# A change to a kernel

A Trainium2 kernel in raw Bass. Each change is traced through the code before it is run; then its result is given, and at the end why.

## The inputs

The reference program's inputs, by name, type and shape:

~~~text
L0_attn_x: float32 [4, 2048, 256]
L0_attn_weight_qkv: float32 [256, 768]
L0_attn_out_w: float32 [256, 256]
L0_attn_out_b: float32 [256]
L0_ffn_W_r: float32 [256, 256]
L0_ffn_W_k: float32 [256, 256]
L0_ffn_W_v: float32 [256, 256]
L0_ffn_mu_r: float32 [256]
L0_ffn_mu_k: float32 [256]
~~~

## The kernel

This version passes the check below. Parts that the changes do not touch are left out, as marked.

~~~python
from contextlib import ExitStack
import concourse.bass as bass
from concourse import mybir
F32 = mybir.dt.float32
F32R = mybir.dt.float32r
F16 = mybir.dt.float16
ALU = mybir.AluOpType
ACT = mybir.ActivationFunctionType
P = 128
BLK = 512
EPS = 1e-5
def sandwich(nc, x, w_qkv, out_w, out_b, w_r, w_k, w_v, mu_r, mu_k, out):
    NB, N, D = x.shape
    LOW = D // 4
    HALVES = D // P
    NJ = N // BLK
    NT = BLK // P
    NC = N // BLK
    NKT = N // P
# ... lines 20 to 25 left out
    xb = x.rearrange("b (j t p) d -> b j p t d", p=P, t=NT)
    ob = out.rearrange("b (j t p) d -> b j p t d", p=P, t=NT)
    ctx = ExitStack()
    with ctx:
# ... lines 30 to 35 left out
        ident = sb("ident", [P, P])
        QK, OUT, KEY, REC, VAL = range(5)
        wt_hi = sb("wt_hi", [P, 5, HALVES, D], F32R)
        wt_lo = sb("wt_lo", [P, 5, HALVES, D], F32R)
        w_half = sb("w_half", [P, 3 * D], F16)
        bias_row = sb("bias_row", [P, D])
        mu = sb("mu", [P, 2, HALVES])
        one_minus_mu = sb("one_minus_mu", [P, 2, HALVES])
        minus_half = sb("minus_half", [P, NT])
        eps = sb("eps", [P, NT])
        zeros = sb("zeros", [P, NT])
# ... lines 47 to 59 left out
        probs = sb("probs", [P, NT, N])
# ... lines 61 to 69 left out
        x_res = sb("x_res", [P, NT, D])
        res = sb("res", [P, NT, D])
        att = sb("att", [P, NT, D])
        gate = sb("gate", [P, NT, D])
        st = sb("st", [P, NT, 6])
        mv = sb("mv", [P, NT, 2])
        var_eps = sb("var_eps", [P, NT])
        rstd = sb("rstd", [P, NT])
        minus_mean = sb("minus_mean", [P, NT])
        shift = sb("shift", [P, NT])
        gst = sb("gst", [P, NT, 6])
        gmv = sb("gmv", [P, NT, 2])
        gvar_eps = sb("gvar_eps", [P, NT])
        grstd = sb("grstd", [P, NT])
        gminus_mean = sb("gminus_mean", [P, NT])
        gshift = sb("gshift", [P, NT])
        xt = sb("xt", [P, HALVES, BLK + 1])
        tmp = sb("tmp", [P, 2, HALVES, BLK])
        mixed = sb("mixed", [P, 2, HALVES, BLK])
        xm_hi = sb("xm_hi", [P, 2, HALVES, BLK], F32R)
        xm_lo = sb("xm_lo", [P, 2, HALVES, BLK], F32R)
        yk_hi = sb("yk_hi", [P, HALVES, BLK], F32R)
        yk_lo = sb("yk_lo", [P, HALVES, BLK], F32R)
        S = [bank(f"S{i}") for i in range(4)]
        T = S
        Y = [bank(f"Y{i}") for i in range(HALVES)]
        M = [bank(f"M{i}") for i in range(2)]
        def f32(ap):
            return ap.bitcast(F32)
        def pair(ap):
            return ap.rearrange("p (t d) -> p t d", t=2)
# ... lines 101 to 114 left out
        pv_done = sem("pv_done"); y_hi_made = sem("y_hi_made"); y_lo_made = sem("y_lo_made")
        sum_made = sem("sum_made"); inv_made = sem("inv_made"); o_done = sem("o_done"); att_made = sem("att_made")
        res_in = sem("res_in"); stored = sem("stored")
        stats = sem("stats"); moments = sem("moments"); eps_added = sem("eps_added"); mean_turned = sem("mean_turned")
        rstd_made = sem("rstd_made"); shift_made = sem("shift_made")
        att_normed = sem("att_normed"); res_made = sem("res_made"); mix_in_made = sem("mix_in_made")
        mix_in_turned = sem("mix_in_turned"); xt_made = sem("xt_made"); carried = sem("carried")
        prev_part = sem("prev_part"); mixed_made = sem("mixed_made"); xm_hi_made = sem("xm_hi_made")
        xm_lo_made = sem("xm_lo_made")
        key_done = sem("key_done"); relu_made = sem("relu_made"); sq_made = sem("sq_made"); sq_hi_made = sem("sq_hi_made")
        sq_lo_made = sem("sq_lo_made")
        rec_done = sem("rec_done"); rec_exp = sem("rec_exp"); rec_plus = sem("rec_plus"); rec_made = sem("rec_made")
        val_done = sem("val_done"); gated_made = sem("gated_made")
        g_stats = sem("g_stats"); g_moments = sem("g_moments"); g_eps_added = sem("g_eps_added")
        g_mean_turned = sem("g_mean_turned"); g_rstd_made = sem("g_rstd_made"); g_shift_made = sem("g_shift_made")
        g_normed = sem("g_normed"); out_made = sem("out_made")
        waited = sem("waited")
        EXPS = NT + 1
        stage_qkv = [probs[:, 0, h * 3 * D:(h + 1) * 3 * D] for h in range(HALVES)]
        stage_w = probs[:, 1, :].rearrange("p (w h c) -> p w h c", w=4, h=HALVES)
        STAGED = (out_w, w_k, w_r, w_v)
# ... lines 136 to 141 stand in the diff
            def load_x(b, i):
                n = x_in[i]
                sp.dma_start(xin[:, i, :, 0:LOW], xb[b, i, :, :, D - LOW:D]).then_inc(n, 16)
# ... lines 145 to 153 stand in the diff
            sp.dma_start(stage_qkv[0][LOW:P, :], w_qkv[0:LOW, :]).then_inc(qkv_in, 16)
            sp.dma_start(stage_qkv[1], w_qkv[LOW:D - LOW, :]).then_inc(qkv_in, 16)
            load_x(0, 0)
            load_x(0, 1)
            for i, w in enumerate(STAGED):
                sp.dma_start(stage_w[:, i], w.rearrange("(h p) c -> p h c", p=P)).then_inc(w_in, 16)
            for i in range(2, NJ):
                load_x(0, i)
            sp.dma_start(bias_row[:, :], out_b.rearrange("(a n) -> a n", a=1).broadcast_to([P, D])).then_inc(vec_in, 16)
            for i, m in enumerate((mu_r, mu_k)):
                for h in range(HALVES):
                    sp.dma_start(mu[:, i, h:h + 1], m[h * P:(h + 1) * P].rearrange("(p a) -> p a", a=1)).then_inc(vec_in, 16)
            sp.dma_start(x_res[:, :, :], xb[0, 0]).then_inc(res_in, 16)
            with sp.Fori(0, NB - 1) as b:
                sp.wait_ge(x_turned, (b + 1) * NJ)
                sp.wait_ge(v_lo_made, (b + 1) * NJ)
                for i in range(NJ):
                    load_x(b + 1, i)
                with sp.Fori(0, NJ - 1) as j:
                    block_io(b * NJ + j, (b, j), (b, j + 1))
# ... lines 174 to 181 stand in the diff
            pool.memset(minus_half[:, :], -0.5).then_inc(consts_made, 1)
            pool.memset(eps[:, :], EPS).then_inc(consts_made, 1)
            pool.memset(zeros[:, :], 0.0).then_inc(consts_made, 1)
            pool.wait_ge(ident_zero, 1)
            pool.affine_select(out=ident[:, :], in_=ident[:, :], compare_op=ALU.not_equal, fill=1.0, base=0,
                               pattern=[[-1, P]], channel_multiplier=1).then_inc(ident_made, 1)
            pool.wait_ge(consts_made, 3)
            def rsqrt(p, i):
                n = p * 2 + i
                pool.wait_ge(moments, (n + 1) * NT)
                pool.tensor_tensor(var_eps[:, :], mv[:, :, 1], eps[:, :], ALU.add).then_inc(eps_added, 1)
                if i == 0:
                    pool.tensor_tensor(minus_mean[:, :], zeros[:, :], mv[:, :, 0], ALU.subtract).then_inc(mean_turned, 1)
                pool.wait_ge(eps_added, n + 1)
                pool.tensor_tensor(rstd[:, :], var_eps[:, :], minus_half[:, :], ALU.pow).then_inc(rstd_made, 1)
                if i == 0:
                    pool.wait_ge(rstd_made, n + 1)
                    pool.wait_ge(mean_turned, p + 1)
                    pool.tensor_tensor(shift[:, :], minus_mean[:, :], rstd[:, :], ALU.mult).then_inc(shift_made, 1)
            def gate_rsqrt(p):
                pool.wait_ge(g_moments, (p + 1) * NT)
                pool.tensor_tensor(gvar_eps[:, :], gmv[:, :, 1], eps[:, :], ALU.add).then_inc(g_eps_added, 1)
                pool.tensor_tensor(gminus_mean[:, :], zeros[:, :], gmv[:, :, 0], ALU.subtract).then_inc(g_mean_turned, 1)
                pool.wait_ge(g_eps_added, p + 1)
                pool.tensor_tensor(grstd[:, :], gvar_eps[:, :], minus_half[:, :], ALU.pow).then_inc(g_rstd_made, 1)
                pool.wait_ge(g_rstd_made, p + 1)
                pool.wait_ge(g_mean_turned, p + 1)
                pool.tensor_tensor(gshift[:, :], gminus_mean[:, :], grstd[:, :], ALU.mult).then_inc(g_shift_made, 1)
            def pre_rsqrt(n, i):
                pool.wait_ge(pre_moments, (n + 1) * NT)
                pool.tensor_tensor(pvar_eps[:, i, :], pmv[:, i, :, 1], eps[:, :], ALU.add).then_inc(pre_eps, 1)
                pool.wait_ge(pre_eps, n + 1)
                pool.tensor_tensor(prstd[:, i, :], pvar_eps[:, i, :], minus_half[:, :], ALU.pow).then_inc(pre_rstd, 1)
            def split_low(p, i):
                for h in range(HALVES):
                    pool.wait_ge(xm_hi_made, p * 4 + 2 * i + h + 1)
                    pool.tensor_tensor(xm_lo[:, i, h, :], mixed[:, i, h, :], f32(xm_hi[:, i, h, :]),
                                       ALU.subtract).then_inc(xm_lo_made, 1)
            def values_low(b, blocks):
                for i in blocks:
                    tiles = slice(i * NT, (i + 1) * NT)
# ... lines 223 to 225 left out
            def finish(p):
                gate_rsqrt(p)
                for t in range(NT):
                    pool.wait_ge(g_normed, p * NT + t + 1)
                    pool.tensor_tensor(gate[:, t, :], gate[:, t, :], res[:, t, :], ALU.add).then_inc(out_made, 1)
# ... lines 231 to 237 left out
            def score_stage(g, post, older, first):
                if older:
                    finish(g - 2)
                if first is not None:
                    values_low(first, range(0, NJ // 2))
                if post:
                    add_attention(g - 1)
                if first is not None:
                    values_low(first, range(NJ // 2, NJ))
            def carry(p, next_first):
                if next_first:
                    pool.memset(xt[:, :, 0:1], 0.0).then_inc(carried, 1)
                else:
                    pool.tensor_copy(xt[:, :, 0:1], xt[:, :, BLK:BLK + 1]).then_inc(carried, 1)
            def value_stage(g, post, next_x, next_first):
                p = g - 1
                if next_x is not None:
                    pre_rsqrt(next_x[0] * NJ + next_x[1], next_x[1])
                if post:
                    split_low(p, 0)
                if next_x is not None:
                    pre_rsqrt(next_x[0] * NJ + next_x[1] + 1, next_x[1] + 1)
                if post:
                    split_low(p, 1)
                    carry(p, next_first)
                    for m in range(HALVES):
                        pool.wait_ge(sq_made, p * 2 + m + 1)
                        pool.wait_ge(sq_hi_made, p * 2 + m + 1)
                        pool.tensor_tensor(yk_lo[:, m, :], mixed[:, 1, m, :], f32(yk_hi[:, m, :]),
                                           ALU.subtract).then_inc(sq_lo_made, 1)
            for i in range(NJ):
                pre_rsqrt(i, i)
            pool.memset(xt[:, :, 0:1], 0.0).then_inc(carried, 1)
            score_stage(0, False, False, 0)
            value_stage(0, False, None, False)
            score_stage(1, True, False, None)
            value_stage(1, True, None, False)
            with pool.Fori(0, NB - 1) as b:
                for j in range(2, NJ):
                    score_stage(b * NJ + j, True, True, None)
                    value_stage(b * NJ + j, True, (b + 1, (j - 2) * XPER), False)
                score_stage(b * NJ + NJ, True, True, b + 1)
                value_stage(b * NJ + NJ, True, None, True)
                score_stage(b * NJ + NJ + 1, True, True, None)
                value_stage(b * NJ + NJ + 1, True, None, False)
# ... lines 283 to 291 stand in the diff
                return act.activation(out_, in_, ACT.Copy)
            def round_low(n, i, again=True):
                act.wait_ge(pre_normed, (n + 1) * NT)
                if again:
                    act.wait_ge(xn_made, n)
                copy(x_half[:, :, :], xin[:, i, :, 0:P]).then_inc(x_half_made, 1)
                act.wait_ge(x_half_made, n + 1)
                copy(xin[:, i, :, 0:P], x_half[:, :, :]).then_inc(xn_made, 1)
            def x_out_low(n, i, banks):
                act.wait_ge(x_turned, n + 1)
                copy(xt_low[:, i * BLK:(i + 1) * BLK], banks[0][:, :]).then_inc(xt_low_made, 1)
            def x_out_high(i, banks):
                copy(xt_hi[:, i * BLK:(i + 1) * BLK], banks[1][:, :]).then_inc(xt_hi_made, 1)
            def x_out(n, i, banks):
                x_out_low(n, i, banks)
                x_out_high(i, banks)
            def query_out(g, m, banks):
                act.wait_ge(q_done, g * HALVES + m + 1)
                copy(q_hi[:, m, :], banks[m][:, :]).then_inc(q_hi_made, 1)
# ... lines 311 to 313 left out
            def attention_out(p):
                act.wait_ge(pv_done, (p + 1) * NKT)
                for m in range(HALVES):
                    copy(yk_hi[:, m, :], Y[m][:, :]).then_inc(y_hi_made, 1)
# ... lines 318 to 327 left out
            def gate_norm(p):
                act.wait_ge(g_shift_made, p + 1)
                for t in range(NT):
                    act.activation(gate[:, t, :], gate[:, t, :], ACT.Identity, bias=gshift[:, t:t + 1],
                                   scale=grstd[:, t:t + 1]).then_inc(g_normed, 1)
            def attention_norm(p):
                act.wait_ge(shift_made, p + 1)
                for t in range(NT):
                    act.activation(att[:, t, :], att[:, t, :], ACT.Identity, bias=shift[:, t:t + 1],
                                   scale=rstd[:, t:t + 1]).then_inc(att_normed, 1)
            def before(p, i):
                for h in range(HALVES):
                    act.wait_ge(xt_made, p * 2 + h + 1)
                    act.activation(tmp[:, i, h, :], xt[:, h, 0:BLK], ACT.Copy,
                                   scale=one_minus_mu[:, i, h:h + 1]).then_inc(prev_part, 1)
            def split_high(p, i):
                for h in range(HALVES):
                    act.wait_ge(mixed_made, p * 4 + 2 * i + h + 1)
                    copy(xm_hi[:, i, h, :], mixed[:, i, h, :]).then_inc(xm_hi_made, 1)
            def mix_in_out(p):
                act.wait_ge(carried, p + 1)
                for h in range(HALVES):
                    act.wait_ge(mix_in_turned, p * 2 + h + 1)
                    copy(xt[:, h, 1:BLK + 1], M[h][:, :]).then_inc(xt_made, 1)
            def relu(p):
                act.wait_ge(mixed_made, p * 4 + 4)
                for m in range(HALVES):
                    act.wait_ge(key_done, p * 2 + m + 1)
                    act.activation(tmp[:, 1, m, :], M[m][:, :], ACT.Relu).then_inc(relu_made, 1)
            def squares(p):
                act.wait_ge(xm_lo_made, p * 4 + 4)
                for m in range(HALVES):
                    act.wait_ge(relu_made, p * 2 + m + 1)
                    act.activation(mixed[:, 1, m, :], tmp[:, 1, m, :], ACT.Square).then_inc(sq_made, 1)
                    act.activation(yk_hi[:, m, :], tmp[:, 1, m, :], ACT.Square).then_inc(sq_hi_made, 1)
            def receptance(p):
                for i in range(2):
                    act.wait_ge(rec_done, p * 2 + i + 1)
                    act.activation(tmp[:, 0, i, :], M[i][:, :], ACT.Exp, scale=-1.0).then_inc(rec_exp, 1)
            def score_stage(g, post, older, first):
                if post and first is None:
                    attention_out(g - 1)
                if first is not None:
                    x_out(first * NJ + 2, 2, Y)
                    x_out(first * NJ + 3, 3, M)
                if older:
                    gate_norm(g - 2)
                if first is not None:
                    for i in range(NJ):
                        copy(v_hi[:, i * NT:(i + 1) * NT, :], xin[:, i, :, :]).then_inc(v_hi_made, 1)
                for t in range(NT - 1):
                    if post and t == 1:
                        attention_norm(g - 1)
                    row_exp(g, t)
                softmax_exp(g, NT - 1, slice(0, BLK), part_sum[:, 0:1])
# ... lines 383 to 423 left out
            copy(w_half[:, :], stage_qkv[0]).then_inc(w_half_made, 1)
            act.wait_ge(w_half_made, 1)
            copy(stage_qkv[0], w_half[:, :]).then_inc(w_rounded, 1)
            def weight_turned(i):
                act.wait_ge(w_turned, i + 1)
                copy(turned_w[:, i], pair(W_BANKS[i][:, :])).then_inc(w_copied, 1)
            def weight_high(w, bank):
                copy(wt_hi[:, w], pair(bank[:, :])).then_inc(w_hi_made, 1)
# ... lines 432 to 448 left out
            score_stage(0, False, False, 0)
            value_stage(0, False, None, True)
            score_stage(1, True, False, None)
            act.wait_ge(mu_made, 1)
            value_stage(1, True, None, True)
            with act.Fori(0, NB - 1) as b:
                for j in range(2, NJ):
                    score_stage(b * NJ + j, True, True, None)
                    value_stage(b * NJ + j, True, (b + 1, (j - 2) * XPER), j + 1 < NJ, b + 1 if j + 1 == NJ else None)
                next_batch(b + 1)
                score_stage(b * NJ + NJ, True, True, b + 1)
                value_stage(b * NJ + NJ, True, None, True)
                score_stage(b * NJ + NJ + 1, True, True, None)
                value_stage(b * NJ + NJ + 1, True, None, True)
# ... lines 463 to 481 stand in the diff
                return dve.tensor_tensor(out_lo, psum, f32(hi), ALU.subtract)
            def pre_stat(b, i):
                dve.wait_ge(x_in[i], (b + 1) * 48)
                for t in range(NT):
                    dve.bn_stats(pst[:, i, t, :], xin[:, i, t, :]).then_inc(pre_stats, 1)
                dve.wait_ge(pre_stats, (b * NJ + i + 1) * NT)
                dve.sem_inc(waited, 1)
                for t in range(NT):
                    dve.bn_aggr(pmv[:, i, t, :], pst[:, i, t, :]).then_inc(pre_moments, 1)
            def pre_norm(b, i):
                dve.wait_ge(pre_rstd, b * NJ + i + 1)
                for t in range(NT):
                    o = xin[:, i, t, :]
                    dve.tensor_scalar(o, o, pmv[:, i, t, 0:1], prstd[:, i, t:t + 1],
                                      ALU.subtract, ALU.mult).then_inc(pre_normed, 1)
            def x_low(n, i, banks):
                cols = slice(i * BLK, (i + 1) * BLK)
                dve.wait_ge(xt_hi_made, n + 1)
                low_part(xt_lo[:, cols], banks[1][:, :], xt_hi[:, cols]).then_inc(xt_lo_made, 1)
            def queries_low(g, banks):
                for m in range(HALVES):
                    dve.wait_ge(q_hi_made, g * HALVES + m + 1)
                    low_part(q_lo[:, m, :], banks[m][:, :], q_hi[:, m, :]).then_inc(q_lo_made, 1)
# ... lines 505 to 518 left out
            def attention_low(p):
                for m in range(HALVES):
                    dve.wait_ge(y_hi_made, p * 2 + m + 1)
                    low_part(yk_lo[:, m, :], Y[m][:, :], yk_hi[:, m, :]).then_inc(y_lo_made, 1)
# ... lines 523 to 528 left out
            def attention(p, t):
                dve.wait_ge(o_done, p * 2 + t // 2 + 1)
                dve.wait_ge(inv_made, p + 1)
                dve.scalar_tensor_tensor(out=att[:, t, :], in0=M[t // 2][:, (t % 2) * D:(t % 2 + 1) * D],
                                         scalar=inv_sum[:, t:t + 1], in1=bias_row[:, :],
                                         op0=ALU.mult, op1=ALU.add).then_inc(att_made, 1)
            def tile_moments(p, i):
                dve.wait_ge(stats, (p * 2 + i + 1) * NT)
                dve.sem_inc(waited, 1)
                for t in range(NT):
                    dve.bn_aggr(mv[:, t, :], st[:, t, :]).then_inc(moments, 1)
            def attention_stat(p, t):
                dve.wait_ge(att_made, p * NT + t + 1)
                dve.bn_stats(st[:, t, :], att[:, t, :]).then_inc(stats, 1)
            def res_stat(p, t):
                dve.wait_ge(res_made, p * NT + t + 1)
                dve.bn_stats(st[:, t, :], res[:, t, :]).then_inc(stats, 1)
            def mix_in(p):
                dve.wait_ge(rstd_made, p * 2 + 2)
                for t in range(NT):
                    dve.tensor_scalar(att[:, t, :], res[:, t, :], mv[:, t, 0:1], rstd[:, t:t + 1],
                                      ALU.subtract, ALU.mult).then_inc(mix_in_made, 1)
            def mixes(p, i):
                for h in range(HALVES):
                    dve.wait_ge(prev_part, p * 4 + 2 * i + h + 1)
                    dve.scalar_tensor_tensor(out=mixed[:, i, h, :], in0=xt[:, h, 1:BLK + 1], scalar=mu[:, i, h:h + 1],
                                             in1=tmp[:, i, h, :], op0=ALU.mult, op1=ALU.add).then_inc(mixed_made, 1)
            def one_plus(p):
                for i in range(2):
                    dve.wait_ge(rec_exp, p * 2 + i + 1)
                    dve.tensor_scalar(tmp[:, 0, i, :], tmp[:, 0, i, :], 1.0, None, ALU.add).then_inc(rec_plus, 1)
            def sigmoid(p, t):
                i, cols = t // 2, slice((t % 2) * D, (t % 2 + 1) * D)
                dve.wait_ge(rec_plus, p * 2 + i + 1)
                dve.reciprocal(tmp[:, 0, i, cols], tmp[:, 0, i, cols]).then_inc(rec_made, 1)
            def gated(p, older):
                for i in range(2):
                    dve.wait_ge(val_done, p * 2 + i + 1)
                    dve.wait_ge(rec_made, p * NT + 2 * i + 2)
                    if older:
                        dve.wait_ge(stored, p * 16)
                    dve.tensor_tensor(gate[:, 2 * i:2 * i + 2, :], pair(M[i][:, :]), pair(tmp[:, 0, i, :]),
                                      ALU.mult).then_inc(gated_made, 1)
            def gated_stats(p):
                for t in range(NT):
                    dve.wait_ge(gated_made, p * 2 + t // 2 + 1)
                    dve.bn_stats(gst[:, t, :], gate[:, t, :]).then_inc(g_stats, 1)
                dve.wait_ge(g_stats, (p + 1) * NT)
                dve.sem_inc(waited, 1)
                for t in range(NT):
                    dve.bn_aggr(gmv[:, t, :], gst[:, t, :]).then_inc(g_moments, 1)
# ... lines 580 to 615 left out
            def value_stage(g, post, older, next_x, next_query, next_b=None):
# ... lines 617 to 645 left out
            def weight_low(i):
                w, src = ((QK, QK_BANK), *zip((KEY, REC, VAL), W_BANKS[4:]), (OUT, OUT_BANK))[i]
                dve.wait_ge(w_hi_made, i + 1)
                low_part(wt_lo[:, w], pair(src[:, :]), wt_hi[:, w]).then_inc(w_lo_made, 1)
# ... lines 650 to 665 left out
            dve.tensor_scalar(one_minus_mu[:, :, :], mu[:, :, :], -1.0, 1.0, ALU.mult, ALU.add).then_inc(mu_made, 1)
            score_stage(0, False, False, 0)
            value_stage(0, False, False, None, True)
            score_stage(1, True, False, None)
            value_stage(1, True, False, None, True)
            with dve.Fori(0, NB - 1) as b:
                for j in range(2, NJ):
                    score_stage(b * NJ + j, True, True, None)
                    value_stage(b * NJ + j, True, True, (b + 1, (j - 2) * XPER), j + 1 < NJ,
                                b + 1 if j + 1 == NJ else None)
                next_batch(b + 1)
                score_stage(b * NJ + NJ, True, True, b + 1)
                value_stage(b * NJ + NJ, True, True, None, True)
                score_stage(b * NJ + NJ + 1, True, True, None)
                value_stage(b * NJ + NJ + 1, True, True, None, True)
# ... lines 681 to 705 stand in the diff
                pe.matmul(out_, a_hi, b_hi, start=start, stop=False)
                pe.matmul(out_, a_hi, b_lo, start=False, stop=False)
                return pe.matmul(out_, a_lo, b_hi, start=False, stop=stop)
            def two(out_, a_hi, a_lo, b, start, stop):
                pe.matmul(out_, a_hi, b, start=start, stop=False)
                return pe.matmul(out_, a_lo, b, start=False, stop=stop)
            def turn_x(n, i, banks):
                pe.wait_ge(xn_made, n + 1)
                for t in range(NT):
                    for band in range(HALVES):
                        mm = pe.transpose(banks[band][:, t * P:(t + 1) * P],
                                          xin[:, i, t, band * P:(band + 1) * P], ident[:, :])
                mm.then_inc(x_turned, 1)
            def queries(j, banks):
                tokens = bass.ds(j * BLK, BLK)
                for m in range(HALVES):
                    cols = slice(m * P, (m + 1) * P)
# ... lines 723 to 725 left out
            def next_batch(b):
                pe.wait_ge(xt_low_made, b * NJ + 1)
                pe.wait_ge(xt_lo_made, b * NJ + 1)
                pe.wait_ge(gated_made, (b * NJ - 1) * 2)
                queries(0, M)
                turn_x(b * NJ + 1, 1, S[2:])
            def scores(g, u):
# ... lines 733 to 735 left out
                rows, cols = slice(t * P, (t + 1) * P), slice(c * BLK, (c + 1) * BLK)
# ... lines 737 to 739 left out
            def turn_probs(g, kt):
# ... lines 741 to 744 left out
                for t in range(NT):
                    mm = pe.transpose(T[kt % 4][:, t * P:(t + 1) * P], probs[:, t, kt * P:(kt + 1) * P], ident[:, :])
                mm.then_inc(p_turned, 1)
            def by_rows(a_hi, a_lo, w, done):
                for t in range(NT):
                    rows = slice(t * P, (t + 1) * P)
                    for h in range(HALVES):
                        mm = three(M[t // 2][:, (t % 2) * D:(t % 2 + 1) * D], a_hi[:, h, rows], a_lo[:, h, rows],
# ... lines 753 to 755 left out
            def project_out(p):
                pe.wait_ge(y_lo_made, p * 2 + 2)
                by_rows(yk_hi, yk_lo, OUT, o_done)
            def turn_mix_in(p):
                pe.wait_ge(mix_in_made, p * NT + NT)
                for h in range(HALVES):
                    for t in range(NT):
                        mm = pe.transpose(M[h][:, t * P:(t + 1) * P], att[:, t, h * P:(h + 1) * P], ident[:, :])
                    mm.then_inc(mix_in_turned, 1)
            def mix_keys(p):
                pe.wait_ge(xm_lo_made, p * 4 + 4)
                pe.wait_ge(rec_exp, p * 2 + 2)
                for m in range(HALVES):
                    cols = slice(m * P, (m + 1) * P)
                    for h in range(HALVES):
                        mm = three(M[m][:, :], wt_hi[:, KEY, h, cols], wt_lo[:, KEY, h, cols], xm_hi[:, 1, h, :],
                                   xm_lo[:, 1, h, :], h == 0, h == HALVES - 1)
                    mm.then_inc(key_done, 1)
            def receptance(p):
                pe.wait_ge(xm_lo_made, p * 4 + 2)
                by_rows(xm_hi[:, 0], xm_lo[:, 0], REC, rec_done)
            def mix_values(p):
                pe.wait_ge(sq_lo_made, p * 2 + 2)
                by_rows(yk_hi, yk_lo, VAL, val_done)
            def score_stage(g, post, first, next_query, next_b=None):
                p = g - 1
                pe.wait_ge(q_lo_made, (g + 1) * HALVES)
                for u in range(UNITS):
                    if first is not None and 1 <= u < NC:
                        pe.wait_ge(xt_low_made, first * NJ + u + 1)
                        pe.wait_ge(xt_lo_made, first * NJ + u + 1)
                    scores(g, u)
                    if first is not None:
                        if u == 0:
                            if post:
                                pe.wait_ge(y_lo_made, p * 2 + 2)
                            turn_x(first * NJ + 2, 2, Y)
                        if u == 1:
                            turn_x(first * NJ + 3, 3, M)
                    if post and u == (2 if first is None else 3):
                        project_out(p)
                if next_query is not None:
                    queries(next_query, M)
                if next_b is not None:
                    turn_x(next_b * NJ, 0, M)
            def value_stage(g, post, first, next_query, next_b=None):
# ... lines 802 to 834 left out
            def turn_weight(i):
                for h in range(HALVES):
                    for e in range(HALVES):
                        mm = pe.transpose(W_BANKS[i][:, h * D + e * P:h * D + (e + 1) * P],
                                          sources[i][e][:, h * P:(h + 1) * P], ident[:, :])
                mm.then_inc(w_turned, 1)
            def multiply_weights(a, b, to):
                pe.wait_ge(w_copied, b + 1)
                for e in range(HALVES):
                    for h in range(HALVES):
                        mm = pe.matmul(to[:, e * D:(e + 1) * D], turned_w[:, a, h, e * P:(e + 1) * P],
                                       turned_w[:, b, h, :], start=h == 0, stop=h == HALVES - 1)
                mm.then_inc(w_multiplied, 1)
# ... lines 848 to 862 left out
            value_stage(0, False, 0, 1)
            score_stage(1, True, None, 2)
            value_stage(1, True, None, 2)
            with pe.Fori(0, NB - 1) as b:
                for j in range(2, NJ):
                    following = j + 1 if j + 1 < NJ else None
                    next_b = b + 1 if following is None else None
                    score_stage(b * NJ + j, True, None, following, next_b)
                    value_stage(b * NJ + j, True, None, following, next_b)
                next_batch(b + 1)
                score_stage(b * NJ + NJ, True, b + 1, 1)
                value_stage(b * NJ + NJ, True, b + 1, 1)
                score_stage(b * NJ + NJ + 1, True, None, 2)
                value_stage(b * NJ + NJ + 1, True, None, 2)
            for j in range(2, NJ):
# ... lines 878 to 889 stand in the diff
    import numpy as np
    import concourse.bacc as bacc
    from concourse.bass_utils import run_bass_kernel_spmd
    nc = bacc.Bacc("TRN2", target_bir_lowering=False, num_devices=1)
    arrays, args = {}, []
    for name in _INS:
        a = np.ascontiguousarray(inputs[name])
        arrays[f"in_{name}"] = a
        args.append(nc.dram_tensor(f"in_{name}", a.shape, mybir.dt.from_np(a.dtype), kind="ExternalInput").ap())
    shape = arrays["in_L0_attn_x"].shape
    out = nc.dram_tensor("out_x", shape, F32, kind="ExternalOutput").ap()
    sandwich(nc, *args, out)
    r = run_bass_kernel_spmd(nc, [arrays], core_ids=[0])
    return r.results[0]["out_x"]
~~~

## The check

Each version is built for the chip and then run in the instruction-level simulator with its race detector on. The run must end, and the outputs must be finite and agree with the reference within bounds. A version can fail by a data race, a semaphore race, a deadlock, NaN or inf, wrong values, a read of memory that it has not written, or a refusal by the build. The simulator fills memory that was never written with NaN and refuses most reads of bytes that still belong to an earlier tile. The race detector takes semaphore waits and drains, with what follows from them, as order. Queue order serves between TensorE's matmuls and transposes, except in the row-tile case below; on another engine it does not order a compute instruction's write after an earlier compute instruction's read, whatever the distance. It also counts as data races, when nothing orders them, two engines on one PSUM bank and 32-partition quadrant, reads included; two matmuls from different row tiles of one tiling mode into one bank and quadrant; and two Pool instructions in which different Q7 cores both read or both write the same 16 partitions, the cores being counted from each operand's start partition. A wait on an engine's compute instruction covers its earlier compute instructions. Most reads of SBUF or PSUM bytes last written under another tensor's name are refused, padding included.

## Change 1, to the kernel above

~~~diff
--- before.py
+++ after.py
@@ -136,6 +136,14 @@
         turned_w = probs[:, 2, :].rearrange("p (w h c) -> p w h c", w=4, h=HALVES)
         W_BANKS = S + M + Y[:1]
         QK_BANK, OUT_BANK = Y[1], S[2]
+        last = NB * NJ - 1
+        PT = NT // 2
+        last_res = probs[:, 2, 0:NT * D].rearrange("p (t d) -> p t d", t=NT)
+        last_rec = probs[:, 3, 0:2 * BLK].rearrange("p (i c) -> p i c", i=2)
+        def half_tiles(a):
+            return range(a * PT, (a + 1) * PT)
+        def half_cols(a):
+            return slice(a * PT * P, (a + 1) * PT * P)
         block = ctx.enter_context(nc.Block())
         @block.sync
         def _(sp):
@@ -145,9 +153,8 @@
                 sp.dma_start(xin[:, i, :, LOW:2 * LOW], xb[b, i, :, :, 0:LOW]).then_inc(n, 16)
                 sp.dma_start(xin[:, i, :, 2 * LOW:D], xb[b, i, :, :, LOW:D - LOW]).then_inc(n, 16)
             def block_io(g, at, following):
-                if following is not None:
-                    sp.wait_ge(res_made, (g + 1) * NT)
-                    sp.dma_start(x_res[:, :, :], xb[following]).then_inc(res_in, 16)
+                sp.wait_ge(res_made, (g + 1) * NT)
+                sp.dma_start(x_res[:, :, :], xb[following]).then_inc(res_in, 16)
                 sp.wait_ge(out_made, (g + 1) * NT)
                 sp.dma_start(ob[at], gate[:, :, :]).then_inc(stored, 16)
             sp.dma_start(stage_qkv[0][0:LOW, :], w_qkv[D - LOW:D, :]).then_inc(qkv_in, 16)
@@ -174,8 +181,11 @@
                 block_io(b * NJ + NJ - 1, (b, NJ - 1), (b + 1, 0))
             with sp.Fori(0, NJ - 1) as j:
                 block_io((NB - 1) * NJ + j, (NB - 1, j), (NB - 1, j + 1))
-            block_io(NB * NJ - 1, (NB - 1, NJ - 1), None)
-            sp.wait_ge(stored, NB * NJ * 16)
+            for a in range(2):
+                tiles = slice(a * PT, (a + 1) * PT)
+                sp.wait_ge(out_made, last * NT + (a + 1) * PT)
+                sp.dma_start(ob[NB - 1, NJ - 1][:, tiles, :], gate[:, tiles, :]).then_inc(stored, 16)
+            sp.wait_ge(stored, (NB * NJ + 1) * 16)
         @block.gpsimd
         def _(pool):
             pool.memset(ident[:, :], 0.0).then_inc(ident_zero, 1)
@@ -283,9 +293,51 @@
             for g in range((NB - 1) * NJ + 2, NB * NJ):
                 score_stage(g, True, True, None)
                 value_stage(g, True, None, False)
-            score_stage(NB * NJ, True, True, None)
-            value_stage(NB * NJ, True, None, True)
-            finish(NB * NJ - 1)
+            def half_rsqrt(i, a):
+                n = last * 2 + 2 * i + a + 1
+                t = slice(a * PT, (a + 1) * PT)
+                pool.wait_ge(moments, (last * 2 + i) * NT + (a + 1) * PT)
+                pool.tensor_tensor(var_eps[:, t], mv[:, t, 1], eps[:, t], ALU.add).then_inc(eps_added, 1)
+                if i == 0:
+                    pool.tensor_tensor(minus_mean[:, t], zeros[:, t], mv[:, t, 0], ALU.subtract).then_inc(mean_turned, 1)
+                pool.wait_ge(eps_added, n)
+                pool.tensor_tensor(rstd[:, t], var_eps[:, t], minus_half[:, t], ALU.pow).then_inc(rstd_made, 1)
+                if i == 0:
+                    pool.wait_ge(rstd_made, n)
+                    pool.wait_ge(mean_turned, last + a + 1)
+                    pool.tensor_tensor(shift[:, t], minus_mean[:, t], rstd[:, t], ALU.mult).then_inc(shift_made, 1)
+            def half_gate_rsqrt(a):
+                n = last + a + 1
+                t = slice(a * PT, (a + 1) * PT)
+                pool.wait_ge(g_moments, last * NT + (a + 1) * PT)
+                pool.tensor_tensor(gvar_eps[:, t], gmv[:, t, 1], eps[:, t], ALU.add).then_inc(g_eps_added, 1)
+                pool.tensor_tensor(gminus_mean[:, t], zeros[:, t], gmv[:, t, 0], ALU.subtract).then_inc(g_mean_turned, 1)
+                pool.wait_ge(g_eps_added, n)
+                pool.tensor_tensor(grstd[:, t], gvar_eps[:, t], minus_half[:, t], ALU.pow).then_inc(g_rstd_made, 1)
+                pool.wait_ge(g_rstd_made, n)
+                pool.wait_ge(g_mean_turned, n)
+                pool.tensor_tensor(gshift[:, t], gminus_mean[:, t], grstd[:, t], ALU.mult).then_inc(g_shift_made, 1)
+            for a in range(2):
+                half_rsqrt(0, a)
+            finish(last - 1)
+            for a in range(2):
+                half_rsqrt(1, a)
+            for a in range(2):
+                c = half_cols(a)
+                for place, i in enumerate((1, 0)):
+                    for h in range(HALVES):
+                        pool.wait_ge(xm_hi_made, last * 4 + a * 4 + place * 2 + h + 1)
+                        pool.tensor_tensor(xm_lo[:, i, h, c], mixed[:, i, h, c], f32(xm_hi[:, i, h, c]),
+                                           ALU.subtract).then_inc(xm_lo_made, 1)
+            for a in range(2):
+                c = half_cols(a)
+                for m in range(HALVES):
+                    pool.wait_ge(sq_made, last * 2 + a * 2 + m + 1)
+                    pool.wait_ge(sq_hi_made, last * 2 + a * 2 + m + 1)
+                    pool.tensor_tensor(yk_lo[:, m, c], mixed[:, 1, m, c], f32(yk_hi[:, m, c]),
+                                       ALU.subtract).then_inc(sq_lo_made, 1)
+            for a in range(2):
+                half_gate_rsqrt(a)
         @block.scalar
         def _(act):
             def copy(out_, in_):
@@ -463,19 +515,55 @@
             for g in range((NB - 1) * NJ + 2, NB * NJ):
                 score_stage(g, True, True, None)
                 value_stage(g, True, None, g + 1 < NB * NJ)
-            last = NB * NJ - 1
             attention_out(last)
+            for a in range(2):
+                act.wait_ge(shift_made, last + a + 1)
+                for t in half_tiles(a):
+                    act.activation(att[:, t, :], att[:, t, :], ACT.Identity, bias=shift[:, t:t + 1],
+                                   scale=rstd[:, t:t + 1]).then_inc(att_normed, 1)
             gate_norm(last - 1)
-            attention_norm(last)
-            mix_in_out(last)
-            before(last, 0)
-            before(last, 1)
-            split_high(last, 0)
-            split_high(last, 1)
-            receptance(last)
-            relu(last)
-            squares(last)
-            gate_norm(last)
+            def half_mix_in_out(a):
+                start = a * PT * P
+                act.wait_ge(mix_in_turned, last * 2 + a + 1)
+                for h in range(HALVES):
+                    copy(xt[:, h, 1 + start:1 + start + PT * P], pair(Y[a][:, :])[:, h, :]).then_inc(xt_made, 1)
+                for i in (1, 0):
+                    for h in range(HALVES):
+                        act.wait_ge(xt_made, last * 2 + a * 2 + h + 1)
+                        act.activation(tmp[:, i, h, half_cols(a)], xt[:, h, start:start + PT * P], ACT.Copy,
+                                       scale=one_minus_mu[:, i, h:h + 1]).then_inc(prev_part, 1)
+            def half_split_high(a, place):
+                c, i = half_cols(a), (1, 0)[place]
+                for h in range(HALVES):
+                    n = last * 4 + a * 4 + place * 2 + h + 1
+                    act.wait_ge(mixed_made, n)
+                    copy(xm_hi[:, i, h, c], mixed[:, i, h, c]).then_inc(xm_hi_made, 1)
+            def half_squares(a):
+                c = half_cols(a)
+                act.wait_ge(key_done, last * 2 + a + 1)
+                for m in range(HALVES):
+                    act.activation(tmp[:, 1, m, c], pair(S[a][:, :])[:, m, :], ACT.Relu).then_inc(relu_made, 1)
+                act.wait_ge(xm_lo_made, last * 4 + a * 4 + 2)
+                for m in range(HALVES):
+                    act.wait_ge(relu_made, last * 2 + a * 2 + m + 1)
+                    act.activation(mixed[:, 1, m, c], tmp[:, 1, m, c], ACT.Square).then_inc(sq_made, 1)
+                    act.activation(yk_hi[:, m, c], tmp[:, 1, m, c], ACT.Square).then_inc(sq_hi_made, 1)
+            act.wait_ge(carried, last + 1)
+            half_mix_in_out(0)
+            half_split_high(0, 0)
+            half_split_high(0, 1)
+            half_mix_in_out(1)
+            half_split_high(1, 0)
+            half_split_high(1, 1)
+            for a in range(2):
+                half_squares(a)
+                act.wait_ge(rec_done, last * 2 + a + 1)
+                act.activation(last_rec[:, a, :], S[2 + a][:, :], ACT.Exp, scale=-1.0).then_inc(rec_exp, 1)
+            for a in range(2):
+                act.wait_ge(g_shift_made, last + a + 1)
+                for t in half_tiles(a):
+                    act.activation(gate[:, t, :], gate[:, t, :], ACT.Identity, bias=gshift[:, t:t + 1],
+                                   scale=grstd[:, t:t + 1]).then_inc(g_normed, 1)
         @block.vector
         def _(dve):
             def low_part(out_lo, psum, hi):
@@ -681,25 +769,63 @@
             for g in range((NB - 1) * NJ + 2, NB * NJ):
                 score_stage(g, True, True, None)
                 value_stage(g, True, True, None, g + 1 < NB * NJ)
-            last = NB * NJ - 1
+            def half_moments(i, a):
+                dve.wait_ge(stats, (last * 2 + i) * NT + (a + 1) * PT)
+                dve.sem_inc(waited, 1)
+                for t in half_tiles(a):
+                    dve.bn_aggr(mv[:, t, :], st[:, t, :]).then_inc(moments, 1)
             attention_low(last)
             inverse_sums(last)
+            for a in range(2):
+                for t in half_tiles(a):
+                    attention(last, t)
+                for t in half_tiles(a):
+                    attention_stat(last, t)
+                half_moments(0, a)
             gated_stats(last - 1)
+            dve.wait_ge(res_in, (last + 1) * 16)
+            for a in range(2):
+                for t in half_tiles(a):
+                    dve.wait_ge(att_normed, last * NT + t + 1)
+                    dve.tensor_tensor(last_res[:, t, :], x_res[:, t, :], att[:, t, :], ALU.add).then_inc(res_made, 1)
+                for t in half_tiles(a):
+                    dve.wait_ge(res_made, last * NT + t + 1)
+                    dve.bn_stats(st[:, t, :], last_res[:, t, :]).then_inc(stats, 1)
+                half_moments(1, a)
+            for a in range(2):
+                dve.wait_ge(rstd_made, last * 2 + 2 + a + 1)
+                for t in half_tiles(a):
+                    dve.tensor_scalar(att[:, t, :], last_res[:, t, :], mv[:, t, 0:1], rstd[:, t:t + 1],
+                                      ALU.subtract, ALU.mult).then_inc(mix_in_made, 1)
+            for a in range(2):
+                start = a * PT * P
+                for place, i in enumerate((1, 0)):
+                    for h in range(HALVES):
+                        dve.wait_ge(prev_part, last * 4 + a * 4 + place * 2 + h + 1)
+                        dve.scalar_tensor_tensor(out=mixed[:, i, h, half_cols(a)], in0=xt[:, h, 1 + start:1 + start + PT * P],
+                                                 scalar=mu[:, i, h:h + 1], in1=tmp[:, i, h, half_cols(a)],
+                                                 op0=ALU.mult, op1=ALU.add).then_inc(mixed_made, 1)
+            for a in range(2):
+                dve.wait_ge(rec_exp, last * 2 + a + 1)
+                dve.tensor_scalar(last_rec[:, a, :], last_rec[:, a, :], 1.0, None, ALU.add).then_inc(rec_plus, 1)
+                dve.wait_ge(rec_plus, last * 2 + a + 1)
+                dve.reciprocal(last_rec[:, a, :], last_rec[:, a, :]).then_inc(rec_made, PT)
+            dve.wait_ge(stored, last * 16)
+            for a in range(2):
+                dve.wait_ge(val_done, last * 2 + a + 1)
+                dve.wait_ge(rec_made, last * NT + (a + 1) * PT)
+                dve.tensor_tensor(gate[:, a * PT:(a + 1) * PT, :], pair(M[a][:, :]), pair(last_rec[:, a, :]),
+                                  ALU.mult).then_inc(gated_made, 1)
+                dve.wait_ge(gated_made, last * 2 + a + 1)
+                for t in half_tiles(a):
+                    dve.bn_stats(gst[:, t, :], gate[:, t, :]).then_inc(g_stats, 1)
+                dve.wait_ge(g_stats, last * NT + (a + 1) * PT)
+                dve.sem_inc(waited, 1)
+                for t in half_tiles(a):
+                    dve.bn_aggr(gmv[:, t, :], gst[:, t, :]).then_inc(g_moments, 1)
             for t in range(NT):
-                attention(last, t)
-                attention_stat(last, t)
-            tile_moments(last, 0)
-            for t in range(NT):
-                res_stat(last, t)
-            tile_moments(last, 1)
-            mix_in(last)
-            mixes(last, 0)
-            mixes(last, 1)
-            one_plus(last)
-            for t in range(NT):
-                sigmoid(last, t)
-            gated(last, True)
-            gated_stats(last)
+                dve.wait_ge(g_normed, last * NT + t + 1)
+                dve.tensor_tensor(gate[:, t, :], gate[:, t, :], last_res[:, t, :], ALU.add).then_inc(out_made, 1)
         @block.tensor
         def _(pe):
             def three(out_, a_hi, a_lo, b_hi, b_lo, start, stop):
@@ -878,12 +1004,37 @@
                 following = j + 1 if j + 1 < NJ else None
                 score_stage((NB - 1) * NJ + j, True, None, following)
                 value_stage((NB - 1) * NJ + j, True, None, following)
-            last = NB * NJ - 1
-            project_out(last)
-            turn_mix_in(last)
-            receptance(last)
-            mix_keys(last)
-            mix_values(last)
+            def half_rows(a, to, a_hi, a_lo, w, done):
+                for t in half_tiles(a):
+                    rows, cols = slice(t * P, (t + 1) * P), slice((t % PT) * D, (t % PT + 1) * D)
+                    for h in range(HALVES):
+                        mm = three(to[:, cols], a_hi[:, h, rows], a_lo[:, h, rows], wt_hi[:, w, h, :], wt_lo[:, w, h, :],
+                                   h == 0, h == HALVES - 1)
+                mm.then_inc(done, 1)
+            for a in range(2):
+                pe.wait_ge(y_lo_made, last * 2 + 2)
+                half_rows(a, M[a], yk_hi, yk_lo, OUT, o_done)
+            for a in range(2):
+                pe.wait_ge(mix_in_made, last * NT + (a + 1) * PT)
+                for h in range(HALVES):
+                    for t in half_tiles(a):
+                        cols = slice((h * PT + t % PT) * P, (h * PT + t % PT + 1) * P)
+                        mm = pe.transpose(Y[a][:, cols], att[:, t, h * P:(h + 1) * P], ident[:, :])
+                mm.then_inc(mix_in_turned, 1)
+            for a in range(2):
+                c = half_cols(a)
+                pe.wait_ge(xm_lo_made, last * 4 + a * 4 + 2)
+                for m in range(HALVES):
+                    cols = slice(m * P, (m + 1) * P)
+                    for h in range(HALVES):
+                        mm = three(pair(S[a][:, :])[:, m, :], wt_hi[:, KEY, h, cols], wt_lo[:, KEY, h, cols], xm_hi[:, 1, h, c],
+                                   xm_lo[:, 1, h, c], h == 0, h == HALVES - 1)
+                mm.then_inc(key_done, 1)
+                pe.wait_ge(xm_lo_made, last * 4 + a * 4 + 4)
+                half_rows(a, S[2 + a], xm_hi[:, 0], xm_lo[:, 0], REC, rec_done)
+            for a in range(2):
+                pe.wait_ge(sq_lo_made, last * 2 + (a + 1) * 2)
+                half_rows(a, M[a], yk_hi, yk_lo, VAL, val_done)
 _INS = ["L0_attn_x", "L0_attn_weight_qkv", "L0_attn_out_w", "L0_attn_out_b", "L0_ffn_W_r", "L0_ffn_W_k",
         "L0_ffn_W_v", "L0_ffn_mu_r", "L0_ffn_mu_k"]
 def kernel(**inputs):
~~~

### Trace

1. The diff, in its order.
- Setup: `last`, `PT`, `half_tiles`, `half_cols`; views `last_res` (probs row 2) and `last_rec` (probs row 3).
- SP: `block_io` always loads the next x_res; the last block is stored in two halves (`out_made`, `stored`).
- Pool: the last two stages and `finish(last)` become half-size rsqrt, xm_lo, yk_lo and gate rsqrt work; the last `carry` goes.
- ACT: the tail works by halves, from Y[a], S[a], S[2+a].
- DVE: the tail works by halves, and takes over the residual add (`res_made`) and the final add (`out_made`).
- PE: the tail writes M[a], Y[a], S[a], S[2+a], M[a].

2. Shapes. The stage_w view and D = HALVES*P give D = 256, N = 2048, NT = 4, PT = 2. `last_res` takes 1024 of 2048 columns of row 2, and `last_rec` 1024 of row 3. Both fit, are disjoint and carry the name probs, so a read under another name does not arise. Are earlier probs reads over? DVE passes `y_hi_made`, which ACT raises after `pv_done (last+1)*NKT`, and PE reaches that after the last probs transposes. ACT writes last_rec only after `rec_done`. That closes reuse.

3. SP counts. x_res is loaded once at the start and once per `block_io`, of which there are `last`; `res_in` ends at (last+1)*16, exactly what DVE waits for. Stores: last*16 + 32 = (NB*NJ+1)*16. The two final stores share `stored`, but the only later wait asks for the full total. DVE's `wait_ge(stored, last*16)` stands before `gate` is rewritten, and the final stores depend on that rewrite, so no other increment can meet it.

4. Semaphores that change engine. Are `res_made` and `out_made` racy when DVE takes over? SP waits `res_made >= last*NT` before issuing the load whose `res_in` DVE awaits, so DVE's increments follow that wait. For `out_made`, SP's wait at last*NT precedes the store that raises `stored` to last*16, and DVE waits for it. Both hand-overs are ordered.

5. Pool counts. `eps_added` and `rstd_made` stand at last*2 on entry; n takes +1, +2, +3, +4 for (i,a) = (0,0), (0,1), (1,0), (1,1). `mean_turned` and `shift_made` go to last+1, last+2. DVE's mix-in waits for last*2+3 and last*2+4. `carried`: 1 at start plus one carry for each p up to last-1 gives last+1, ACT's wait, so dropping the last carry starves nobody.

6. Small statistics buffers. DVE rewrites `st` for the residual: is its own earlier `bn_aggr` read finished? The path is moments, Pool shift, ACT `att_normed`, DVE wait, per half. `mv` follows the same path after Pool's reads. `rstd` is rewritten at i=1 after moments that depend on `att_normed` of that half, so ACT's reads are over. `gst`, `gmv`, `gshift` and `grstd` are freed by finish(last-1), then by `stored`. Closed.

7. Possible deadlock in the reordered start. Pool waits first for moments of half 0 and half 1; DVE gives both before `gated_stats(last-1)`, needing only `o_done`. Then finish(last-1) needs g_moments (now issued) and ACT `g_normed`; ACT runs the attention norms first, needing only shifts already made, then gate_norm(last-1). DVE waits for `att_normed` afterwards. No cycle.

8. Mix-in. PE transposes tile t, band h to Y[a] columns (h*2 + t%2)*128; `pair(Y[a])[:, h, :]` reads columns h*256 onward, in token order. The a=0 copy fills xt 1..256, a=1 fills 257..512. The shifted read for a=1 is 256..511; column 256 comes from a=0 and `xt_made` last*2+3 covers it. Column 0 comes from Pool's carry. ACT's a=1 write misses DVE's a=0 read of 1..256. Old readers of Y (ACT, then DVE) finish before `y_lo_made`, which PE awaited.

9. Order of halves. `prev_part`, `mixed_made`, `xm_hi_made` and `xm_lo_made` all run a, place (i=1 then 0), h in producer and consumer. Example a=1, place 0, h=1: +6 everywhere. Keys wait for +2 and +6, receptance +4 and +8. Totals fit.

10. Overwrites in place. ACT's Relu writes tmp[:,1,m,c] that DVE's mix read: `key_done` follows xm_lo, which follows `mixed_made` for i=1. Square writes mixed[:,1] after `xm_lo_made` +2 / +6, past Pool's read. yk_hi and yk_lo are overwritten after `key_done`, which covers PE's output projection. Second-half columns do not meet first-half ones. att is rewritten after `rstd_made`, past both the add and ACT's norm.

11. PSUM banks. Keys go to S[0], S[1] and receptance to S[2], S[3]; the old T/S readers finished before pv. While ACT reads S[0], PE writes S[2], S[1] or S[3]. DVE reads M[0] while PE writes M[1]; values enter M after DVE's attention reads, which precede mix_in. Each accumulation group in a bank is complete before the next `start`, so the bit clearing that the Trainium skill's PSUM page describes loses nothing.

12. Wait chain of the middle: ACT does every split before `half_squares(0)`; Pool does all four xm_lo pairs before yk_lo; PE issues keys and receptance for both halves before VAL. ACT's half 1 needs only those. DVE's reciprocals need `rec_exp`, and its gate product `val_done`. No cycle.

13. `dve.reciprocal(...).then_inc(rec_made, PT)` adds 2. The count is right: last*NT+2, then +4, matching the waits. But is an increment of 2 legal on a compute instruction? The Trainium skill's quick reference says compute semaphores increment by 1, without saying whether more is refused. This stays open; the printed code has no compute increment above 1 to compare with.

14. End. gate is written by DVE, read by bn_stats, and normalised by ACT after `g_shift_made`, which follows `g_moments` behind the `g_stats` wait. `g_normed` +t+1 releases the final add with last_res, then `out_made` releases SP at +2 and +4. Operands are legal: Pool touches only SBUF, and no DVE instruction has two PSUM inputs.

15. Forecast: no race, cycle or wrong index appears. The riskiest new access is last_res in probs, closed by `act.wait_ge(pv_done, (p + 1) * NKT)` and DVE's `y_hi_made` wait. The remaining doubt is the increment by PT. A pass is expected.

Verdict before the run: it passes the check (chance of passing: 83 in 100).

### Result

The version passed the check.

## Why change 1 passed

A near version failed with a data race:

~~~text
PsumBankConflict: PSUM bank conflict (core 0): DVE READ(Y0) and the earlier Activation READ(Y0) both use PSUM bank 4, partitions 0-31, and nothing orders them: the earlier instruction is Activation instruction #878 and engine DVE is only synchronized with Activation instructions through #876.
Prior Instruction I-2043 : ACT Activation out=[dt.float32r@yk_hi_set+256:[[1024, 128], [1, 256]]] in=[dt.float32@Y0_set+256:[[512, 128], [1, 256]], 0, 1, 0] func=ActivationFunctionType.Copy  update:S[y_hi_made]++1
[cut]
~~~

From that version to this one (the hunks that bear on the fault; 5 others are left out):

~~~diff
--- before.py
+++ after.py
@@ -516,9 +516,5 @@
                 score_stage(g, True, True, None)
                 value_stage(g, True, None, g + 1 < NB * NJ)
-            act.wait_ge(pv_done, (last + 1) * NKT)
-            for a in range(2):
-                c = half_cols(a)
-                for m in range(HALVES):
-                    copy(yk_hi[:, m, c], Y[m][:, c]).then_inc(y_hi_made, 1)
+            attention_out(last)
             for a in range(2):
                 act.wait_ge(shift_made, last + a + 1)
@@ -779,9 +775,5 @@
                 for t in half_tiles(a):
                     dve.bn_aggr(mv[:, t, :], st[:, t, :]).then_inc(moments, 1)
-            for a in range(2):
-                c = half_cols(a)
-                for m in range(HALVES):
-                    dve.wait_ge(y_hi_made, last * 2 + a * 2 + m + 1)
-                    low_part(yk_lo[:, m, c], Y[m][:, c], yk_hi[:, m, c]).then_inc(y_lo_made, 1)
+            attention_low(last)
             inverse_sums(last)
             for a in range(2):
~~~

The easiest place to break is the sharing of PSUM banks between halves. ACT and DVE both read Y after the attention product, and Y is then reused for the mix-in.

In this version ACT calls `attention_out(last)`, which copies each whole bank `Y[m][:, :]` once. DVE's `attention_low(last)` waits `y_hi_made >= p * 2 + m + 1` before it reads that bank, so ACT has finished with Y[m] before DVE touches it. The later stages give each half its own bank: Y[a] for the mix-in, S[a] for the keys, S[2 + a] for receptance.

The near version split by columns inside a bank: ACT ran `copy(yk_hi[:, m, c], Y[m][:, c])` for both halves. After the first half's copy of Y[0], DVE could read `Y[m][:, c]` while ACT's second-half copy, the `yk_hi_set+256` from `Y0_set+256` in the message, read the same bank. DVE was synchronized only through Activation #876, and the conflict is with #878. Different columns do not help: the rule, in the check's text and the Trainium skill's PSUM page, is one bank and 32-partition quadrant, reads included.

The near version's other hunks are left out, and the message tests only the reads of Y[0].

On a chip. No chip run of this version is shown, and a pass in the simulator leaves that open.

The trace in hindsight. The forecast was right, and steps 8 and 11 decide it. Step 8 closes Y by ACT, then DVE, then `y_lo_made`; step 11 gives each half its own S bank. Neither names the ACT and DVE reads of Y at the attention split as a risk, although the printed `dve.wait_ge(y_hi_made, p * 2 + m + 1)` orders them. Step 15 ranks `last_res` in probs as riskiest instead, so the real risk is closed only in part.

Step 13 is true in "the printed code has no compute increment above 1 to compare with": apart from the reciprocal that it asks about, which raises 2, none is printed. The result settles that doubt: the build takes it.

Steps 2 and 11 rest on left-out lines for probs and S readers.

To carry over. When a stage is split into halves that two engines work on in turn, check that each half has its own PSUM bank or 32-partition quadrant, or that each access is ordered after the other engine's earlier accesses to that bank and quadrant, as here, where one engine finishes the whole bank before the other starts; disjoint columns of one bank and quadrant do not separate two readers.
